# A change to a kernel

A Trainium2 kernel in Tile. Each change is traced through the code before it is run; then its result is given, and at the end why.

## The kernel

This version passes the check below. Parts that the changes do not touch are left out, as marked.

~~~python
import math
from contextlib import ExitStack
import numpy as np
import concourse.bass as bass
import concourse.tile as tile
from concourse import mybir
from concourse.masks import make_identity
F32 = mybir.dt.float32
I32 = mybir.dt.int32
U32 = mybir.dt.uint32
AF = mybir.ActivationFunctionType
ALU = mybir.AluOpType
AX = mybir.AxisListType
PSUM = bass.MemoryType.PSUM
DRAM = bass.MemoryType.DRAM
B = 16
S = 112
D = 256
T = B * S
SK = 375
CK = 125
NCH = SK // CK
G4 = 4
NG = B // G4
GC = G4 * S
NEG = -1.0e30
ALL_OFFSETS = list(range(41)) + [128, 96, 384]
OFFS = list(range(40, -1, -1)) + [96]
OFF_ROWS = [ALL_OFFSETS.index(o) for o in OFFS]
NOFF = len(OFFS)
PAD = 96
SKW = 152
class Kern:
    def __init__(self, ctx, tc, ins):
        self.tc, self.nc, self.ins = tc, tc.nc, ins
        nc = self.nc
        self.const = ctx.enter_context(tc.tile_pool(name="const", bufs=1))
        self.ps_pool = ctx.enter_context(tc.tile_pool(name="ps", bufs=8, space=PSUM))
        self.w_pool = ctx.enter_context(tc.tile_pool(name="w", bufs=6))
        self.bc_pool = ctx.enter_context(tc.tile_pool(name="bc", bufs=4))
        self.res_pool = ctx.enter_context(tc.tile_pool(name="res", bufs=1))
        self.dram = ctx.enter_context(tc.tile_pool(name="dram", bufs=1, space=DRAM))
# ... lines 43 to 56 left out
    def bank(self, name):
        return self.ps_pool.tile([128, 512], F32, tag="bank", name=name)
    def weight(self, name, k, n, src=None):
        t = self.w_pool.tile([128, 2048], F32, tag="w", name=f"w_{name}")
        v = t[:, : k * n].rearrange("p (k n) -> p k n", k=k)
        self.nc.sync.dma_start(out=v, in_=self.ins[name] if src is None else src)
        return v
    def brow(self, name, n=D):
        t = self.bc_pool.tile([128, 512], F32, tag="bc", name=f"bc_{name}")
# ... lines 66 to 70 left out
    def col(self, name):
        a, n = COL_AT[name]
        return self.cols_sb[:, a : a + n]
    def shp(self, name):
        a, n = SHAPE_AT[name]
        return self.shape_sb[:, a : a + n]
    def ev(self, out, in_):
        self.n_ev += 1
        if self.n_ev % 2:
            self.nc.vector.tensor_copy(out, in_)
        else:
            self.nc.scalar.copy(out, in_)
    def ev_affine(self, out, in_, scale, bias):
        self.n_ev += 1
        if self.n_ev % 2:
            self.nc.vector.tensor_scalar(out, in_, scale, bias, ALU.mult, ALU.add)
        else:
            self.nc.scalar.activation(out, in_, AF.Identity, bias=bias, scale=scale)
    def transpose(self, out, in_):
        k = in_.shape[0]
        self.nc.tensor.transpose(out, in_, self.ident[:k, :k])
    def mm(self, out, pairs):
        n = len(pairs)
        for i, (l, r) in enumerate(pairs):
            self.nc.tensor.matmul(out, lhsT=l, rhs=r, start=i == 0, stop=i == n - 1)
    def rstd(self, wk, var, eps, name):
        p, n = var.shape
# ... lines 98 to 102 left out
    def stats(self, wk, srcs, name):
        n, p = len(srcs), srcs[0].shape[0]
        st = wk.tile([128, 8, 6], F32, tag="bn_st", bufs=3, name=f"st_{name}")
        mv = wk.tile([128, 8, 2], F32, tag="bn_mv", bufs=3, name=f"mv_{name}")
        for i, s in enumerate(srcs):
            self.nc.vector.bn_stats(st[:p, i, :], s)
            self.nc.vector.bn_aggr(mv[:p, i, :], st[:p, i, :])
        return mv[:p, :n, :]
    def layer_norm(self, wk, src, name, xT=None, nat=None, g=None, b=None, store=None, bufs=2):
        for q in range(NG):
            self.ln_group(
                wk, src, q, name, None if xT is None else xT[:, :, q * GC : (q + 1) * GC],
                None if nat is None else nat[:, q * G4 : (q + 1) * G4, :], g, b, store, bufs,
            )
    def ln_group(self, wk, src, q, name, xT=None, nat=None, g=None, b=None, store=None, bufs=2):
        nc = self.nc
        bs = range(q * G4, (q + 1) * G4)
        mv = self.stats(wk, [src[:, i, :] for i in bs], f"{name}{q}")
        rs = self.rstd(wk, mv[:, :, 1], 1e-5, f"{name}{q}")
        xn = nat
        if nat is None:
            xn = wk.tile([S, G4, D], F32, tag="ln_xn", bufs=bufs, name=f"xn_{name}{q}")
        for j, i in enumerate(bs):
            nc.vector.tensor_scalar(xn[:, j, :], src[:, i, :], mv[:, j, 0:1], rs[:, j : j + 1], ALU.subtract, ALU.mult)
        if store is not None:
            store(q, xn)
        if xT is None:
            return
        for kk in range(2):
            ps = self.bank(f"lnT_{name}{q}{kk}")
            for j in range(G4):
                self.transpose(ps[:, j * S : (j + 1) * S], xn[:, j, kk * 128 : (kk + 1) * 128])
            if g is None:
                self.ev(xT[:, kk, :], ps[:, :GC])
            else:
# ... lines 138 to 149 stand in the diff
    shape[axis] = n
# ... lines 151 to 262 stand in the diff
    sq = wk.tile([128, 16, 64], F32, tag="l2_sq", bufs=1, name=f"sq_{name}")
    for n in range(2):
        nc.scalar.activation(sq[:p, n * 8 : n * 8 + 8, :], banks[n][:p, :].rearrange("p (h d) -> p h d", h=8), AF.Square)
    ss = wk.tile([128, 16], F32, tag="l2_ss", bufs=3, name=f"ss_{name}")
    nc.vector.tensor_reduce(ss[:p], sq[:p], AX.X, ALU.add)
    nm = wk.tile([128, 16], F32, tag="l2_nm", bufs=3, name=f"nm_{name}")
    nc.gpsimd.tensor_tensor(nm[:p], ss[:p], K.phalf[:p], ALU.pow)
    nc.vector.tensor_scalar(nm[:p], nm[:p], 1e-12, None, ALU.max)
    nc.vector.reciprocal(nm[:p], nm[:p])
    for n in range(2):
        nc.vector.tensor_tensor(
            out[:, n * 8 : n * 8 + 8, :],
            banks[n][:p, :].rearrange("p (h d) -> p h d", h=8),
            bcast(nm[:p, n * 8 : n * 8 + 8], 2, 64),
            ALU.mult,
        )
def l0_xattn(K):
    nc, tc = K.nc, K.tc
    wq, wkk, wv = (K.weight(f"L0x_{n}", 2, 1024) for n in ("wq", "wk", "wv"))
    wo = K.weight("L0x_wo", 8, D)
    w1 = K.weight("L0x_w1", 2, 1024)
    w2 = K.weight("L0x_w2", 8, D)
    g1, b1, g2, b2 = (K.col(f"L0x_{n}") for n in ("ln1_g", "ln1_b", "ln2_g", "ln2_b"))
    bo_bc, bm_bc = K.brow("L0x_bo"), K.brow("L0x_b2")
    with tc.tile_pool(name="l0x", bufs=1) as w_all:
        Q = w_all.tile([S, B, D], F32, name="Q")
        x1 = w_all.tile([S, B, D], F32, name="x1")
        with tc.tile_pool(name="l0x_a", bufs=2) as wk:
            qnT = wk.tile([128, 2, T], F32, bufs=1, name="qnT")
# ... lines 292 to 294 left out
            K.layer_norm(wk, K.x, "l0xa", nat=Q)
            K.layer_norm(wk, Q, "l0xb", xT=qnT, g=g1, b=b1)
            for b in range(B):
                nc.gpsimd.tensor_tensor(x1[:, b, :], Q[:, b, :], bo_bc[:S, :], ALU.add)
            for b in range(B):
                cx = wk.tile([CK, NCH, D], F32, tag="cx", bufs=3, name=f"cx{b}")
                nc.sync.dma_start(out=cx, in_=K.ins["ctx"][b].rearrange("(c p) d -> p c d", p=CK))
                mv = K.stats(wk, [cx[:, c, :] for c in range(NCH)], f"cx{b}")
                rs = K.rstd(wk, mv[:, :, 1], 1e-5, f"cx{b}")
                for c in range(NCH):
                    nc.vector.tensor_scalar(cx[:, c, :], cx[:, c, :], mv[:, c, 0:1], rs[:, c : c + 1], ALU.subtract, ALU.mult)
# ... lines 306 to 311 left out
                kn, vn = [], []
# ... lines 313 to 319 left out
                    v = wk.tile([CK, 1024], F32, tag="vn", bufs=4, name=f"vn{b}{c}")
# ... lines 321 to 341 left out
                qT = wk.tile([128, 8, S], F32, tag="qT", name=f"qT{b}")
                oT = wk.tile([128, 8, S], F32, tag="oT", name=f"oT{b}")
# ... lines 344 to 356 left out
        with tc.tile_pool(name="l0x_m", bufs=2) as wk:
# ... lines 358 to 372 left out
def top2(K, wk, vals, name):
# ... lines 374 to 380 left out
    pr = wk.tile([S, 2], F32, tag="t2_pr", name=f"pr_{name}")
# ... lines 382 to 388 left out
def l0_ffn(K):
    nc, tc = K.nc, K.tc
    V = nc.vector
# ... lines 392 to 399 left out
    with tc.tile_pool(name="l0f", bufs=2) as wk, tc.tile_pool(name="l0f1", bufs=1) as w1:
        cst = w1.tile([128, K.ins["l0f_cols"].shape[1]], F32, name="cst")
        nc.sync.dma_start(out=cst, in_=K.ins["l0f_cols"])
        def shp(name):
            lo, n = L0F_AT[name]
            return cst[:, lo : lo + n]
# ... lines 406 to 424 left out
        for h in range(NH):
            X = wk.tile([128, M4, 32], F32, tag="X", bufs=1, name=f"X{h}")
            OH = wk.tile([64, 4, M4, 2], F32, tag="OH", bufs=1, name=f"OH{h}")
            P = wk.tile([128, M4, 2], F32, tag="P", bufs=1, name=f"P{h}")
            for g in range(2):
                q = 2 * h + g
                xT = wk.tile([128, 2, GC], F32, tag="xT", name=f"xT{q}")
# ... lines 432 to 434 left out
                for r in range(4):
                    eng = nc.sync if r % 2 else nc.scalar
# ... lines 437 to 442 left out
                idx, pr = top2(K, wk, lgs, f"u{q}")
# ... lines 444 to 496 left out
            for r in range(2):
                idx, pr = top2(K, wk, lgs[:, r, :], f"d{h}{r}")
# ... lines 499 to 540 left out
def l1_attn(K):
# ... lines 542 to 545 left out
    with tc.tile_pool(name="l1a", bufs=2) as wk, tc.tile_pool(name="l1a1", bufs=1) as w1:
# ... lines 547 to 549 left out
        xT = w1.tile([128, 2, T], F32, name="xT")
        h = w1.tile([128, B, S], F32, name="h")
        K.layer_norm(wk, K.x, "l1a", xT=xT)
        for q in range(NG):
# ... lines 554 to 564 left out
            hq = h[:, q * G4 : (q + 1) * G4, :].rearrange("p b s -> p (b s)")
            nc.vector.scalar_tensor_tensor(hq, ps[:, :GC], K.col("L1a_Bb"), s2, ALU.add, ALU.mult)
        k = 1
        while k < S:
            for q in range(NG):
                hq = h[:, q * G4 : (q + 1) * G4, :]
# ... lines 571 to 596 left out
    K.nc.sync.dma_start(out=t, in_=K.ins["ctxT"][:, :, b * SK : (b + 1) * SK])
# ... lines 598 to 600 left out
    K.nc.sync.dma_start(out=mi, in_=K.ins["mask"][b])
# ... lines 602 to 604 left out
def softmax_rows(K, wk, banks, scale, neg, name):
# ... lines 606 to 608 left out
    mx = wk.tile([S, n], F32, tag="sm_mx", bufs=3, name=f"mx_{name}")
    sm = wk.tile([S, n], F32, tag="sm_sm", bufs=3, name=f"sm_{name}")
    for i, ps in enumerate(banks):
        if neg is None:
            nc.vector.tensor_reduce(mx[:, i : i + 1], ps[:S, :SK], AX.X, ALU.max)
        else:
            nc.vector.tensor_tensor_reduce(
                out=e[:, i, :], in0=ps[:S, :SK], in1=neg, scale=1.0, scalar=-3.0e38,
                op0=ALU.add, op1=ALU.max, accum_out=mx[:, i : i + 1],
            )
    nc.vector.tensor_scalar(mx, mx, -scale, None, ALU.mult)
    for i, ps in enumerate(banks):
        src = ps[:S, :SK] if neg is None else e[:, i, :]
        nc.scalar.activation(e[:, i, :], src, AF.Exp, bias=mx[:, i : i + 1], scale=scale, accum_out=sm[:, i : i + 1])
    nc.vector.reciprocal(sm, sm)
    return e, sm
HROW = 16
def head16(ap):
    return ap.rearrange("p (h d) -> p h d", h=16)
def head_block(t, g):
    return t[:, 4 * g : 4 * g + 4, :].rearrange("p h d -> p (h d)")
def padded_tiles(K, pool, shape, name, behind=None):
    ts = [pool.tile(shape + [16, 32], F32, tag=f"{name}{i}", name=f"{name}{i}") for i in range(2)]
    for t in ts:
        K.nc.gpsimd.memset(t, 0.0)
        if behind is not None:
            at = (slice(None),) * (len(shape) + 1) + (slice(HROW, HROW + 1),)
            K.nc.gpsimd.memset(t[at], behind)
    return ts
def add_output_bias(K, wk, wo, bv, bo, name):
    bb = wk.tile([128, 2, S], F32, tag="bv_b", bufs=1, name=f"bvb_{name}")
    K.nc.vector.tensor_copy(bb, bcast(bv, 2, S))
    ps = K.bank(f"bo_{name}")
    K.mm(ps[:S, :D], [(bb[:, kk, :], wo[:, kk, :]) for kk in range(2)])
    K.nc.vector.tensor_tensor(bo[:S], bo[:S], ps[:S, :D], ALU.add)
    for b in range(B):
        K.nc.gpsimd.tensor_tensor(K.x[:, b, :], K.x[:, b, :], bo[:S], ALU.add)
def score_banks(K, qT, kT, g, name):
    banks = [K.bank(f"ha_s{name}{g}{j}") for j in range(4)]
    for j in range(4):
        at = slice(32 * j, 32 * j + 32)
        K.nc.tensor.matmul(banks[j][:S, :SK], lhsT=qT[at, g, :], rhs=kT[at, g, :], start=True, stop=True)
    return banks
def head_values(K, po, vp, eT, c, g):
    for j in range(4):
        K.nc.tensor.matmul(
# ... lines 655 to 667 stand in the diff
    on = wk.tile([S, D], F32, tag="hf_on", name=f"hon_{name}")
    nc.vector.tensor_tensor(head16(on), pv[:, :, :16], bcast(rs, 2, 16), ALU.mult)
    ps = K.bank(f"hf_t{name}")
    for kk in range(2):
        K.transpose(ps[:, kk * S : (kk + 1) * S], on[:, kk * 128 : (kk + 1) * 128])
    o2 = wk.tile([128, 2, S], F32, tag="hf_o2", name=f"ho2_{name}")
# ... lines 674 to 680 stand in the diff
    while live:
        for i in list(live):
            try:
                last[i] = next(gens[i])
            except StopIteration:
                live.remove(i)
    return last
def l1_xattn(K):
    nc, tc = K.nc, K.tc
    wq, wkk, wv = (K.weight(f"L1x_{n}", 2, D) for n in ("wq", "wk", "wv"))
    with tc.tile_pool(name="l1x", bufs=2) as wk:
        xT = wk.tile([128, 2, T], F32, bufs=1, name="xT")
        K.layer_norm(wk, K.x, "l1x", xT=xT)
        for q in range(NG):
            qT = wk.tile([128, 2, GC], F32, tag="qT", name=f"qT{q}")
            for m in range(2):
                ps = K.bank(f"l1x_q{q}{m}")
                K.mm(ps[:, :GC], [(wq[:, kk, m * 128 : (m + 1) * 128], xT[:, kk, q * GC : (q + 1) * GC]) for kk in range(2)])
                K.ev(qT[:, m, :], ps[:, :GC])
            for i in range(G4):
# ... lines 701 to 703 left out
                kT = wk.tile([128, 2, SK], F32, tag="kT", name=f"kT{b}")
                v = wk.tile([CK, NCH, D], F32, tag="v", name=f"v{b}")
                for m in range(2):
                    ps = K.bank(f"l1x_k{b}{m}")
                    K.mm(ps[:, :SK], [(wkk[:, kk, m * 128 : (m + 1) * 128], cT[:, kk, :]) for kk in range(2)])
                    K.ev(kT[:, m, :], ps[:, :SK])
                for c in range(NCH):
                    ps = K.bank(f"l1x_v{b}{c}")
                    K.mm(ps[:CK, :D], [(cT[:, kk, c * CK : (c + 1) * CK], wv[:, kk, :]) for kk in range(2)])
                    K.ev(v[:, c, :], ps[:CK, :D])
                ps = K.bank(f"l1x_s{b}")
                K.mm(ps[:S, :SK], [(qT[:, kk, i * S : (i + 1) * S], kT[:, kk, :]) for kk in range(2)])
# ... lines 716 to 720 left out
                K.ev(eT, ps[:CK, : NCH * S].rearrange("p (c s) -> p c s", c=NCH))
# ... lines 722 to 724 left out
class Sorted:
    def __init__(self, K, pool, E, name):
        self.K, self.E, self.name = K, E, name
        self.NT = (2 * T + E * 127) // 128
        self.xd = K.dram.tile([T, D], F32, name=f"{name}_xd")
        self.ys = K.dram.tile([self.NT * 128, D], F32, name=f"{name}_ys")
        self.shapes = pool.tile([128, K.ins["sort_cols"].shape[1]], F32, name=f"{name}_shapes")
        K.nc.sync.dma_start(out=self.shapes, in_=K.ins["sort_cols"])
    def shp(self, name):
        a, n = SORT_AT[name]
        return self.shapes[:, a : a + n]
    def store_rows(self, q, xn):
        self.K.nc.sync.dma_start(out=self.xd[q * GC : (q + 1) * GC, :].rearrange("(b s) d -> s b d", b=G4), in_=xn)
    def place(self, pool, tmp, i8, pr):
        K, E, NT, nm = self.K, self.E, self.NT, self.name
        V = K.nc.vector
        self.pr = pr
# ... lines 742 to 762 left out
        st = tmp.tile([128, E, 14], F32, name=f"{nm}_st")
# ... lines 764 to 775 left out
        V.tensor_tensor(te, bcast(en, 1, NT), bcast(self.shp("tiles")[:, :NT], 2, E), ALU.is_le)
# ... lines 777 to 797 left out
        V.tensor_tensor(ot, bcast(sm[:, 1, :], 2, NT), bcast(self.shp("tiles")[:S, :NT], 1, 2 * B), ALU.is_equal)
        V.tensor_tensor(ot, ot, bcast(self.shp("token")[:S, :], 2, NT), ALU.mult)
        op = tmp.tile([S, 2 * B, 128], F32, name=f"{nm}_op")
        V.tensor_tensor(op, bcast(sm[:, 3, :], 2, 128), bcast(self.shp("rows")[:S, :], 1, 2 * B), ALU.is_equal)
        ps = K.bank(f"{nm}_list")
# ... lines 803 to 811 left out
        K, nm = self.K, self.name
# ... lines 813 to 816 left out
        ps = K.bank(f"{nm}_xT{t}")
        for kk in range(2):
            K.transpose(ps[:, kk * 128 : (kk + 1) * 128], xr[:, kk * 128 : (kk + 1) * 128])
        xT = wk.tile([128, 2, 128], F32, tag="so_xT", bufs=3, name=f"{nm}_xT{t}")
        K.ev(xT.rearrange("p k s -> p (k s)"), ps[:, :256])
        return xT
    def store(self, wk, t, ps, bias=None):
# ... lines 824 to 828 left out
        self.K.nc.sync.dma_start(out=self.ys[t * 128 : (t + 1) * 128, :], in_=y)
    def add(self, wk):
        K = self.K
# ... lines 832 to 860 left out
def l1_ffn(K):
    nc, tc = K.nc, K.tc
    wg = K.weight("L1f_wg", 2, 17)
    with tc.tile_pool(name="l1f", bufs=2) as wk, tc.tile_pool(name="l1f1", bufs=1) as w1:
        so = Sorted(K, w1, 16, "l1f")
        xT = w1.tile([128, 2, T], F32, name="xT")
        K.layer_norm(wk, K.x, "l1f", xT=xT, store=so.store_rows)
        ps = K.bank("l1f_lg")
# ... lines 869 to 872 left out
        mx = w1.tile([S, B], F32, name="mx")
# ... lines 874 to 882 left out
        i8, pr = top2_weights(K, w1, gt, True, "l1f")
# ... lines 884 to 914 left out
def l2_attn(K):
# ... lines 916 to 919 left out
    with tc.tile_pool(name="l2a", bufs=2) as wk, tc.tile_pool(name="l2a1", bufs=1) as w1:
# ... lines 921 to 924 left out
        for i in range(2):
            lefts.append(w1.tile([64, GC], F32, tag=f"left{i}", name=f"left{i}"))
            nc.gpsimd.memset(lefts[i], 0.0)
            nc.gpsimd.memset(lefts[i][:8, :], 1.0)
            rights.append(w1.tile([64, G4, 8, S], F32, tag=f"right{i}", name=f"right{i}"))
# ... lines 930 to 932 left out
            frs.append(w1.tile([S, 8, 64], F32, tag=f"fr{i}", name=f"fr{i}"))
# ... lines 934 to 936 left out
        xT = w1.tile([128, 2, T], F32, name="xT")
        K.layer_norm(wk, K.x, "l2a", nat=nat, xT=xT)
        def scores(q):
# ... lines 940 to 952 left out
            mx = wk.tile([8, G4], F32, tag="mx", name=f"mx{q}")
# ... lines 954 to 961 left out
        def attend(b):
# ... lines 963 to 968 left out
            po = K.bank(f"l2a_o{b}")
# ... lines 970 to 977 left out
            oT = wk.tile([128, 4, S], F32, tag="oT", name=f"oT{b}")
# ... lines 979 to 986 left out
            on = wk.tile([S, D], F32, tag="on", name=f"on{b}")
# ... lines 988 to 1006 left out
        ahead = None
# ... lines 1008 to 1020 left out
def l2_xattn(K):
# ... lines 1022 to 1024 left out
    wo = K.weight("L2x_wo", 2, D)
    with tc.tile_pool(name="l2x", bufs=2) as wk, tc.tile_pool(name="l2x1", bufs=1) as w1:
        vps = padded_tiles(K, w1, [CK, NCH], "vp", behind=1.0)
        kps = padded_tiles(K, w1, [CK, NCH], "kp")
        qps = padded_tiles(K, w1, [S], "qp")
        xT = w1.tile([128, 2, T], F32, name="xT")
        K.layer_norm(wk, K.x, "l2x", xT=xT, bufs=1)
        add_output_bias(K, wk, wo, K.col("L2x_vb"), K.brow("L2x_bo"), "l2x")
        for kk in range(2):
# ... lines 1034 to 1036 left out
        def project(b):
            cT = load_context(K, wk, b)
            kv = wk.tile([CK, NCH, 2, D], F32, tag="kv", name=f"kv{b}")
            kp, vp, qp = kps[b % 2], vps[b % 2], qps[b % 2]
            for c in range(NCH):
                ps = K.bank(f"l2x_kv{b}{c}")
                K.mm(ps[:CK, :], [(cT[:, kk, c * CK : (c + 1) * CK], wkv[:, kk, :]) for kk in range(2)])
                nc.vector.tensor_tensor(kv[:, c].rearrange("p f d -> p (f d)"), ps[:CK, :], bkv[:CK], ALU.add)
            yield
            ps = K.bank(f"l2x_q{b}")
            K.mm(ps[:S, :D], [(xT[:, kk, b * S : (b + 1) * S], wq[:, kk, :]) for kk in range(2)])
            qn = wk.tile([S, D], F32, tag="qn", name=f"qn{b}")
            nc.vector.tensor_tensor(qn, ps[:S, :D], bq[:S], ALU.add)
            mq = K.stats(wk, [qn], f"l2x_q{b}")
            rq = K.rstd(wk, mq[:, :, 1], 1e-6, f"l2x_q{b}")
            mv = K.stats(wk, [kv[:, c, f, :] for c in range(NCH) for f in range(2)], f"l2x_kv{b}")
            rs = K.rstd(wk, mv[:, :, 1], 1e-6, f"l2x_kv{b}")
            nc.vector.tensor_scalar(qp[:, :, :16], head16(qn), mq[:, 0, 0:1], rq[:, 0:1], ALU.subtract, ALU.mult)
            for c in range(NCH):
                for f, (t, eng) in enumerate(((kp, nc.vector), (vp, nc.gpsimd))):
                    i = 2 * c + f
                    eng.tensor_scalar(t[:, c, :, :16], head16(kv[:, c, f, :]), mv[:, i, 0:1], rs[:, i : i + 1], ALU.subtract, ALU.mult)
            yield
            ps = K.bank(f"l2x_qT{b}")
            qT = wk.tile([128, 4, S], F32, tag="qT", name=f"qT{b}")
            for g in range(4):
                K.transpose(ps[:, g * S : (g + 1) * S], head_block(qp, g))
            for g in range(4):
                nc.scalar.activation(qT[:, g, :], ps[:, g * S : (g + 1) * S], AF.Identity, bias=qb[:, g : g + 1], scale=qs[:, g : g + 1])
            kT = wk.tile([128, 4, SK], F32, tag="kT", name=f"kT{b}")
            for g in range(4):
                ps = K.bank(f"l2x_kT{b}{g}")
                for c in range(NCH):
                    K.transpose(ps[:, c * CK : (c + 1) * CK], head_block(kp[:, c], g))
                nc.scalar.activation(kT[:, g, :], ps[:, :SK], AF.Identity, bias=kb[:, g : g + 1], scale=ks[:, g : g + 1])
                if g % 2:
                    yield
            yield qT, kT, vp, load_mask(K, wk, b)
# ... lines 1075 to 1080 left out
                mx = wk.tile([S, 2, 4], F32, tag="mx", bufs=3, name=f"mx{b}{g}")
# ... lines 1082 to 1111 left out
def l2_ffn(K):
    nc, tc = K.nc, K.tc
    wr = K.weight("L2f_wr", 2, 8)
    with tc.tile_pool(name="l2f", bufs=2) as wk, tc.tile_pool(name="l2f1", bufs=1) as w1:
# ... lines 1116 to 1119 left out
        with tc.tile_pool(name="l2f_r", bufs=1) as wr1:
            xT = wr1.tile([128, 2, T], F32, name="xT")
# ... lines 1122 to 1128 left out
            i8, pr = top2_weights(K, w1, lgs, False, "l2f")
# ... lines 1130 to 1158 left out
def l3_generate(K, pool, wg):
    nc = K.nc
    K.l3w, K.l3b = {}, {}
# ... lines 1162 to 1169 left out
        K.l3w[n] = pool.tile([128, k, m], F32, tag=f"l3w_{n}", name=f"l3w_{n}")
    K.l3b["col"] = pool.tile([128, 12], F32, tag="l3b_col", name="l3b_col")
    for n in ("ca", "cp", "cm"):
        K.l3b[n] = pool.tile([128, D], F32, tag=f"l3b_{n}", name=f"l3b_{n}")
    cc = K.col("L3a_bcol").rearrange("p (f n) -> p f n", f=4)
    tmp = wg.tile([128, 12], F32, tag="tmpc", name="l3tmpc")
    for lo, hi, n in ((0, 4, "ca"), (4, 12, "cf")):
        combine(K.l3b["col"][:, lo:hi], [cc[:, i, lo:hi] for i in range(4)], K.col(f"L3a_{n}_Wl_b"), tmp[:, lo:hi])
    for n in ("ca", "cp", "cm"):
        yield
        st = wg.tile([128, 4, 512], F32, tag="st", name=f"str_{n}")
# ... lines 1181 to 1184 left out
    for n, k, m in L3A_W:
        flat = K.l3w[n].rearrange("p k n -> p (k n)")
        for lo in range(0, k * m, 512):
            yield
            st = wg.tile([128, 4, 512], F32, tag="st", name=f"st_{n}{lo}")
# ... lines 1190 to 1192 left out
def l3_attn(K):
    nc, tc = K.nc, K.tc
    ws, bias = K.l3w, K.l3b
    with tc.tile_pool(name="l3a", bufs=2) as wk, tc.tile_pool(name="l3a1", bufs=1) as w1:
# ... lines 1197 to 1200 left out
        vps = [w1.tile([S, 16, 32], F32, tag=f"vp{i}", name=f"vp{i}") for i in range(2)]
# ... lines 1202 to 1208 left out
            nc.vector.tensor_scalar(qb[:, p, :], bias["col"][:, 0:2], par[:, p : p + 1], None, ALU.mult)
        hT, qz, kT = {}, {}, {}
        def project(q):
            at = slice(q * G4, (q + 1) * G4)
            K.ln_group(wk, K.x, q, "l3aa", nat=hs[:, at, :])
            yield
            hT[q] = wk.tile([128, 2, GC], F32, tag="hT", name=f"hT{q}")
            K.ln_group(wk, hs, q, "l3ab", xT=hT[q], g=K.col("L3a_ln1_g"), b=K.col("L3a_ln1_b"))
            for b in range(q * G4, (q + 1) * G4):
                nc.gpsimd.tensor_tensor(hs[:, b, :], hs[:, b, :], bias["cp"][:S], ALU.add)
            yield
            qz[q] = wk.tile([128, 2, 2, GC], F32, tag="qz", name=f"qz{q}")
            kT[q] = wk.tile([128, 2, GC], F32, tag="kT", name=f"kT{q}")
            for m in range(4):
                ps = K.bank(f"l3a_qk{q}{m}")
                K.mm(ps[:, :GC], [(ws["ca"][:, kk, m * 128 : (m + 1) * 128], hT[q][:, kk, :]) for kk in range(2)])
                if m < 2:
                    nc.vector.tensor_scalar(qz[q][:, 0, m, :], ps[:, :GC], par[:, 0:1], qb[:, 0, m : m + 1], ALU.mult, ALU.add)
                    nc.scalar.activation(qz[q][:, 1, m, :], ps[:, :GC], AF.Identity, bias=qb[:, 1, m : m + 1], scale=par[:, 1:2])
                else:
                    nc.scalar.activation(kT[q][:, m - 2, :], ps[:, :GC], AF.Identity, bias=bias["col"][:, m : m + 1])
                yield
        es, pos = {}, {}
        def weights(b, hf):
# ... lines 1233 to 1243 left out
            for u, ps in enumerate(banks):
                pv = ps[:S, :GC].rearrange("p (h s) -> p h s", h=4)
                nc.vector.copy_predicated(pv, bcast(tri, 1, 4), low.rearrange("p (h s) -> p h s", h=4))
                mx = wk.tile([S, 2, 4], F32, tag="mx", bufs=4, name=f"mx{b}{hf}{u}")
# ... lines 1248 to 1253 left out
        def values(b, hf):
            q, i = divmod(b, G4)
            vp = vps[b % 2]
# ... lines 1257 to 1295 left out
        for k, (b, hf) in enumerate(units):
# ... lines 1297 to 1311 left out
def l3_xattn(K):
    nc, tc = K.nc, K.tc
    wq, wkk, wv = (K.weight(f"L3x_{n}", 2, m) for n, m in (("wq", 512), ("wk", 512), ("wv", D)))
    wo = K.weight("L3x_wo", 2, D)
    bq, bk = K.col("L3x_bq"), K.col("L3x_bk")
    with tc.tile_pool(name="l3x", bufs=2) as wk, tc.tile_pool(name="l3x1", bufs=1) as w1:
        vps = padded_tiles(K, w1, [CK, NCH], "vp", behind=1.0)
        shifts = padded_tiles(K, w1, [S], "shift")
        xT = w1.tile([128, 2, T], F32, name="xT")
# ... lines 1321 to 1323 left out
        def first(b):
            q, i = divmod(b, G4)
            if i == 0:
                qTs[q] = wk.tile([128, 4, GC], F32, tag="qT", name=f"qT{q}")
# ... lines 1328 to 1331 left out
            qT = qTs[q][:, :, i * S : (i + 1) * S]
            cT = load_context(K, wk, b)
            kT = wk.tile([128, 4, SK], F32, tag="kT", name=f"kT{b}")
            vp = vps[b % 2]
# ... lines 1336 to 1341 left out
            mx = wk.tile([S, 16], F32, tag="mx", name=f"mx{b}")
# ... lines 1343 to 1358 left out
        def second(b, q2, kT, vp):
            po = K.bank(f"l3x_o{b}")
# ... lines 1361 to 1388 left out
def l3_ffn(K):
    nc, tc = K.nc, K.tc
    with tc.tile_pool(name="l3f_w", bufs=2) as wt:
        ones = wt.tile([128, 128], F32, name="ones")
        nc.vector.memset(ones, 1.0)
        def ternary(name, k, n):
# ... lines 1395 to 1397 left out
            nc.vector.tensor_reduce(sm[:, 0:16], wf.rearrange("p (a c) -> p a c", a=16), AX.X, ALU.add, apply_absolute_value=True)
            nc.vector.tensor_reduce(sm[:, 16:17], sm[:, 0:16], AX.X, ALU.add)
# ... lines 1400 to 1404 left out
            lo = wt.tile([128, 2048], F32, tag="lo", name=f"lo_{name}")
            nc.vector.tensor_scalar(lo, wf, sm[:, 19:20], None, ALU.is_lt)
            nc.vector.scalar_tensor_tensor(wf, wf, sm[:, 18:19], lo, ALU.is_gt, ALU.subtract)
# ... lines 1408 to 1410 left out
    with tc.tile_pool(name="l3f", bufs=2) as wk, tc.tile_pool(name="l3f1", bufs=1) as w1:
        xT = w1.tile([128, 2, T], F32, name="xT")
        K.layer_norm(wk, K.x, "l3f", xT=xT)
        lw, lb = K.col("L3f_ln_w"), K.col("L3f_ln_b")
        for q in range(NG):
            hn = wk.tile([S, G4, 1024], F32, tag="hn", name=f"hn{q}")
            for i in range(G4):
                b = q * G4 + i
                st = wk.tile([S, 2, 6], F32, tag="st", name=f"st{b}")
                mv = wk.tile([S, 2], F32, tag="mv", name=f"mv{b}")
                for n in range(2):
# ... lines 1422 to 1424 left out
                    nc.vector.bn_stats(st[:, n, :], hn[:, i, n * 512 : (n + 1) * 512])
                nc.vector.bn_aggr(mv, st)
                rs = K.rstd(wk, mv[:, 1:2], 1e-5, f"l3f{b}")
                nc.vector.tensor_scalar(hn[:, i, :], hn[:, i, :], mv[:, 0:1], rs, ALU.subtract, ALU.mult)
# ... lines 1429 to 1434 left out
            for i in range(G4):
                ps = K.bank(f"l3f_o{q}{i}")
                K.mm(ps[:S, :D], [(hT[:, m, i * S : (i + 1) * S], wpj[:, m, :]) for m in range(8)])
                K.add_to_x(q * G4 + i, ps[:S, :D])
PHASES = [l0_attn, l0_xattn, l0_ffn, l1_attn, l1_xattn, l1_ffn, l2_attn, l2_xattn, l2_ffn, l3_attn, l3_xattn, l3_ffn]
ROWS = []
COL_AT = {}
SHAPE_AT = {}
SORT_AT = {}
L0F_AT = {}
def lay_w(w):
    w = np.asarray(w)
    o, i = w.shape
# ... lines 1448 to 1458 stand in the diff
    p[:, :16] = w.reshape(16, 16, -1)
    return lay_w(p.reshape(512, -1))
def lay_heads_col(v, behind=0.0):
    p = np.zeros((16, 32), np.float32)
    p[:, :16] = np.asarray(v).reshape(16, 16)
    p[:, HROW] = behind
    return lay_col(p.reshape(-1))
def layout(x):
    f = np.float32
    a = {}
    ROWS.clear()
    COL_AT.clear()
# ... lines 1471 to 1473 left out
    rows, cols, shapes, sorts, l0f = [], [], [], [], []
    def row(name, v):
        ROWS.append(name)
        rows.append(np.asarray(v).reshape(1, D))
    def col(name, v):
        COL_AT[name] = (sum(c.shape[1] for c in cols), v.shape[1])
        cols.append(v)
    def shape(name, v, at=SHAPE_AT, to=shapes):
        full = np.zeros((128, v.shape[1]), f)
        full[: v.shape[0]] = v
        at[name] = (sum(c.shape[1] for c in to), v.shape[1])
        to.append(full)
    def sort(name, v):
        shape(name, v, SORT_AT, sorts)
    a["x"] = np.asarray(x["x"])
# ... lines 1489 to 1499 stand in the diff
        a[f"L0x_{n}"] = lay_w(np.asarray(x[f"L0_xattn_{n}"]).T)
    for n in ("wo", "w2"):
        a[f"L0x_{n}"] = lay_w(np.asarray(x[f"L0_xattn_{n}"]).T)
    for n in ("ln1_g", "ln1_b", "ln2_g", "ln2_b", "b1"):
        col(f"L0x_{n}", lay_col(x[f"L0_xattn_{n}"]))
    row("L0x_bo", x["L0_xattn_bo"])
    row("L0x_b2", x["L0_xattn_b2"])
    p = "L0_ffn_"
    a["L0f_wup"] = lay_w(x[p + "W_up"])
    w = np.tile(np.asarray(x[p + "W_down"]).reshape(64, 64, 64).transpose(1, 2, 0), (2, 1, 1))
    for i in range(2):
        a[f"L0f_wdown{i}"] = np.ascontiguousarray(w[:, i * 32 : (i + 1) * 32, :])
    for n in "AB":
        t = [np.asarray(x[p + f"{n}_{d}"]).reshape(64, 2048) for d in ("up", "down")]
        a[f"L0f_tab{n}"] = np.ascontiguousarray(np.concatenate(t))[:, None]
    col("L0f_sup", np.tile(np.asarray(x[p + "scale_up"])[None], (128, 1)))
    col("L0f_sdown", np.tile(np.asarray(x[p + "scale_down"])[None], (128, 1)))
    n_, p_ = np.arange(112)[:, None], np.arange(128)[None]
    for name, v in (
        ("ones", np.ones((128, 128), f)),
        ("expert", np.arange(128)[:, None] % 64),
        ("perm4", n_ == np.arange(112)[None] % 28 * 4 + np.arange(112)[None] // 28),
        ("mod4", n_ % 4 == p_ // 32),
        ("fourth", n_ // 4 == np.arange(28)[None]),
        ("bup", np.tile(np.asarray(x[p + "bias_up"]).reshape(64, 64), (2, 1))),
        ("bdown", np.tile(np.asarray(x[p + "bias_down"]).reshape(32, 32), (4, 1))),
    ):
        shape(name, v.astype(f), L0F_AT, l0f)
    p = "L1_attn_"
    a["L1a_s1"], a["L1a_s2"], a["L1a_b"] = lay_w(x[p + "s_w1"]), lay_w(x[p + "s_w2"]), lay_w(x[p + "B_w"])
    a["L1a_c"], a["L1a_d"], a["L1a_g"] = lay_w(x[p + "C_w"]), lay_w(x[p + "D_w"]), lay_w(x[p + "g_w"])
    A = np.asarray(x[p + "A"])
    a["L1a_A"] = np.ascontiguousarray(np.stack([A, A.T], 1))
    for n, m in (("sb1", "s_b1"), ("sb2", "s_b2"), ("Bb", "B_b")):
        col(f"L1a_{n}", lay_col(x[p + m]))
    for n, m in (("Cb", "C_b"), ("Db", "D_b"), ("gb", "g_b")):
        row(f"L1a_{n}", x[p + m])
    a["ctxT"] = np.ascontiguousarray(np.asarray(x["ctx_1024"]).reshape(B * SK, 2, 128).transpose(2, 1, 0))
    a["mask"] = np.asarray(x["mask_BxSxS2_ik0"])
    for n in "qkv":
        a[f"L1x_w{n}"] = lay_w(x[f"L1_xattn_W{n}"])
    p = "L1_ffn_"
    a["L1f_wg"] = lay_w(np.concatenate([np.asarray(x[p + "Wg"]), np.asarray(x[p + "Wsg"])]))
    a["L1f_sgate"], a["L1f_sup"], a["L1f_sdown"] = (lay_w(x[p + n]) for n in ("Ws_gate", "Ws_up", "Ws_down"))
    a["L1f_e"] = np.stack([
        np.concatenate([lay_w(x[p + "We_gate"][e]), lay_w(x[p + "We_up"][e]), lay_w(x[p + "We_down"][e]).reshape(128, 2, 128)], 1)
        for e in range(16)
    ])
    shape("iota16", np.tile(np.arange(16, dtype=f)[None], (128, 1)))
    p = "L2_attn_"
    a["L2a_wlr"] = lay_w(np.concatenate([np.asarray(x[p + "Wl"]), np.asarray(x[p + "Wr"])]))
# ... lines 1551 to 1579 left out
    sort("rows", np.tile(np.arange(128, dtype=f)[None], (128, 1)))
    sort("tiles", np.tile(np.arange(44, dtype=f)[None], (128, 1)))
# ... lines 1582 to 1588 left out
    bias = {n: [np.asarray(v) for v in (x[p + n + "_sub_b"][0], x[p + n + "_sub_b"][1], x[p + n + "_W_b"], x[p + n + "_B_b"])] for n in ("ca", "cp", "cf", "cm")}
# ... lines 1590 to 1616 left out
def program(tc, ins, out, phases):
    with ExitStack() as ctx:
        K = Kern(ctx, tc, ins)
# ... lines 1620 to 1622 left out
        for phase in phases:
            if phase in (l2_ffn, l3_attn) and not hasattr(K, "l3pool"):
# ... lines 1625 to 1627 left out
                if phase is l3_attn:
                    with tc.tile_pool(name="l3g", bufs=2) as wg:
# ... lines 1630 to 1635 left out
def kernel(**inputs):
# ... lines 1637 to 1639 left out
    arrays, ins = {}, {}
    for name, v in layout(inputs).items():
        arrays[f"in_{name}"] = v
        ins[name] = nc.dram_tensor(f"in_{name}", v.shape, mybir.dt.from_np(v.dtype), kind="ExternalInput").ap()
# ... lines 1644 to 1647 left out
~~~

## The check

Each version is built for the chip and then run in the instruction-level simulator with its race detector on. The run must end, and the outputs must be finite and agree with the reference within bounds. A version can fail by a data race, a semaphore race, a deadlock, NaN or inf, wrong values, a read of memory that it has not written, or a refusal by the build. The simulator fills memory that was never written with NaN and refuses most reads of bytes that still belong to an earlier tile. Tile gives a tile its slot at its first write; tiles of one tag take their slots in the order in which the code first writes them, while other ready work may be reordered; a deadlock over slots is found when the kernel is built.

## Change 1, to the kernel above

~~~diff
--- before.py
+++ after.py
@@ -138,12 +138,6 @@
                 self.ev_affine(xT[:, kk, :], ps[:, :GC], g[:, kk : kk + 1], b[:, kk : kk + 1])
     def add_to_x(self, b, ps):
         self.nc.vector.tensor_tensor(self.x[:, b, :], self.x[:, b, :], ps, ALU.add)
-    def heads_out(self, wk, po, w, name):
-        oT = wk.tile([128, GC], F32, tag="ho_oT", bufs=2, name=f"hoT_{name}")
-        self.ev(oT, po[:, :GC])
-        pj = self.bank(f"ho_{name}")
-        self.mm(pj[:S, :D], [(oT[:, hq * S : (hq + 1) * S], w[:, hq, :]) for hq in range(4)])
-        return pj[:S, :D]
 def bcast(ap, axis, n):
     a = ap.unsqueeze(axis)
     shape = list(a.shape)
@@ -151,112 +145,130 @@
     return a.to_broadcast(shape)
 def l0_attn(K):
     nc, tc = K.nc, K.tc
+    V = nc.vector
     wqkv = [K.weight(f"L0a_qkv{kk}", 1, 768) for kk in range(2)]
-    wout = K.weight("L0a_out", 4, D)
-    skew = K.dram.tile([2, 64, S * (SKW + 1)], F32, name="skew")
+    wout = K.weight("L0a_out", 2, D)
+    NB = (NOFF + 7) // 8
+    slots = [K.dram.tile([16, S * (SKW + 1)], F32, name=f"skew{i}") for i in range(4)]
     with tc.tile_pool(name="l0a", bufs=2) as wk, tc.tile_pool(name="l0a1", bufs=1) as w1:
-        zero = w1.tile([128, 1071], F32, name="zero")
-        nc.vector.memset(zero, 0.0)
-        nc.scalar.dma_start(
-            out=skew.rearrange("s n e -> (s n) e").rearrange("p (r e) -> p r e", r=16),
-            in_=bcast(zero, 1, 16),
-        )
+        zero = w1.tile([112, 2448], F32, name="zero")
+        V.memset(zero, 0.0)
+        for slot in slots:
+            nc.scalar.dma_start(out=slot.rearrange("n (r e) -> (n r) e", r=7), in_=zero)
         ew = w1.tile([128, NOFF], F32, name="ew")
-        nc.vector.tensor_scalar(ew, K.col("L0a_embed"), 1.0, 0.25, ALU.add, ALU.mult)
-        R = w1.tile([128, 2, NOFF, 32], F32, name="R")
-        head = K.shp("head16x2").rearrange("p (f h) -> p f h", f=2)
+        V.tensor_scalar(ew, K.col("L0a_embed"), 1.0, 0.25, ALU.add, ALU.mult)
+        R = w1.tile([128, 2, NOFF // 2, 2, 32], F32, name="R")
+        head = K.shp("head16x4").rearrange("p (f x h) -> p f x h", f=2, x=2)
         for hf in range(2):
-            nc.vector.tensor_tensor(R[:, hf], bcast(ew, 2, 32), bcast(head[:, hf, :], 1, NOFF), ALU.mult)
+            for x in range(2):
+                e = ew.rearrange("p (a x) -> p a x", x=2)[:, :, x]
+                V.tensor_tensor(R[:, hf, :, x, :], bcast(e, 2, 32), bcast(head[:, hf, x, :], 1, NOFF // 2), ALU.mult)
         bias = w1.tile([S, 16, NOFF], F32, name="bias")
         nc.sync.dma_start(out=bias, in_=K.ins["L0a_pos"].to_broadcast([S, 16, NOFF]))
-        nc.vector.tensor_tensor(bias, bias, bcast(K.shp("band")[:S, :], 1, 16), ALU.add)
-        gain = w1.tile([S, 16], F32, name="gain")
-        nc.sync.dma_start(out=gain, in_=K.ins["L0a_gain"].to_broadcast([S, 16]))
-        xT = w1.tile([128, 2, T], F32, name="xT")
-        K.layer_norm(wk, K.x, "l0a", xT=xT)
-        for q in range(NG):
-            qT = wk.tile([128, 2, GC], F32, tag="qT", name=f"qT{q}")
-            kp = wk.tile([128, 2, G4, PAD + S], F32, tag="kp", name=f"kp{q}")
-            vn = wk.tile([S, G4, 16, 32], F32, tag="vn", bufs=1, name=f"vn{q}")
-            nc.gpsimd.memset(kp[:, :, :, :PAD], 0.0)
-            nc.gpsimd.memset(vn[:, :, :, 16:], 0.0)
+        V.tensor_tensor(bias, bias, bcast(K.shp("band")[:S, :], 1, 16), ALU.add)
+        for kk in range(2):
+            V.tensor_scalar(wout[:, kk, :], wout[:, kk, :], K.col("L0a_gain")[:, kk : kk + 1], None, ALU.mult)
+        vps = padded_tiles(K, w1, [S], "vp", behind=1.0)
+        prs = [w1.tile([128, 2, G4, S], F32, tag=f"pr{i}", name=f"pr{i}") for i in range(4)]
+        for t in prs:
+            nc.gpsimd.memset(t, 0.0)
+        xT, qT, kT, sT = {}, {}, {}, {}
+        def project(q):
+            xT[q] = wk.tile([128, 2, GC], F32, tag="xT", bufs=3, name=f"xT{q}")
+            K.ln_group(wk, K.x, q, "l0a", xT=xT[q])
+            yield
+            qT[q] = wk.tile([128, 2, G4, S], F32, tag="qT", name=f"qT{q}")
+            kT[q] = wk.tile([128, 2, G4, S], F32, tag="kT", name=f"kT{q}")
             for m in range(4):
                 ps = K.bank(f"l0a_qk{q}{m}")
-                K.mm(ps[:, :GC], [(wqkv[kk][:, 0, m * 128 : (m + 1) * 128], xT[:, kk, q * GC : (q + 1) * GC]) for kk in range(2)])
-                if m < 2:
-                    K.ev(qT[:, m, :], ps[:, :GC])
-                else:
-                    K.ev(kp[:, m - 2, :, PAD:], ps[:, :GC].rearrange("p (b s) -> p b s", b=G4))
-            for i in range(G4):
-                c = (q * G4 + i) * S
-                ps = K.bank(f"l0a_v{q}{i}")
-                K.mm(ps[:S, :D], [(xT[:, kk, c : c + S], wqkv[kk][:, 0, 512:768]) for kk in range(2)])
-                K.ev(vn[:, i, :, :16], ps[:S, :D].rearrange("p (h d) -> p h d", h=16))
-            sT = wk.tile([128, 11, GC], F32, tag="sT", bufs=1, name=f"sT{q}")
-            for c in range(11):
-                npq = min(4, NOFF - 4 * c)
-                ps = K.bank(f"l0a_s{q}{c}")
-                prs = []
-                for hf in range(2):
-                    for pi in range(npq):
-                        p = 4 * c + pi
-                        off = OFFS[p]
-                        pr = wk.tile([128, G4, S], F32, tag="pr", bufs=6, name=f"pr{q}_{p}_{hf}")
-                        eng = nc.gpsimd if (2 * p + hf) % 3 == 2 else nc.vector
-                        eng.tensor_tensor(pr, qT[:, hf, :].rearrange("p (b s) -> p b s", b=G4), kp[:, hf, :, PAD - off : PAD - off + S], ALU.mult)
-                        nc.tensor.matmul(
-                            ps[32 * pi : 32 * pi + 32, :GC],
-                            lhsT=R[:, hf, p, :],
-                            rhs=pr.rearrange("p b s -> p (b s)"),
-                            start=hf == 0,
-                            stop=hf == 1,
-                        )
-                K.ev(sT[: 32 * npq, c, :], ps[: 32 * npq, :GC])
-            sc = wk.tile([S, G4, 16, NOFF], F32, tag="sc", bufs=1, name=f"sc{q}")
-            for i in range(G4):
-                for c4 in range(0, 11, 4):
-                    ps = K.bank(f"l0a_st{q}{i}{c4}")
-                    for c in range(c4, min(c4 + 4, 11)):
-                        npq = min(4, NOFF - 4 * c)
-                        K.transpose(ps[:S, (c - c4) * 128 : (c - c4) * 128 + 32 * npq], sT[: 32 * npq, c, i * S : (i + 1) * S])
-                    lo, hi = 4 * c4, min(4 * c4 + 16, NOFF)
-                    nc.vector.tensor_tensor(
-                        sc[:, i, :, lo:hi],
-                        ps[:S, : 32 * (hi - lo)].rearrange("p (o h) -> p h o", h=32)[:, :16, :],
-                        bias[:, :, lo:hi],
-                        ALU.add,
+                K.mm(ps[:, :GC], [(wqkv[kk][:, 0, m * 128 : (m + 1) * 128], xT[q][:, kk, :]) for kk in range(2)])
+                nc.scalar.copy((qT if m < 2 else kT)[q][:, m % 2].rearrange("p b s -> p (b s)"), ps[:, :GC])
+                yield
+        def products(q, c):
+            if c == 0:
+                sT[q] = wk.tile([128, NB, GC], F32, tag="sT", name=f"sT{q}")
+            n = min(8, NOFF - 8 * c)
+            ps = K.bank(f"l0a_s{q}{c}")
+            for p in range(8 * c, 8 * c + n):
+                off, pi = OFFS[p], (p - 8 * c) // 2
+                V.tensor_tensor(prs[p % 4][:, :, :, off:], qT[q][:, :, :, off:], kT[q][:, :, :, : S - off], ALU.mult)
+                if p % 2 == 0:
+                    continue
+                for k in range(4):
+                    x, hf = divmod(k, 2)
+                    nc.tensor.matmul(
+                        ps[32 * pi : 32 * pi + 32, :GC], lhsT=R[:, hf, p // 2, x, :],
+                        rhs=prs[(p - 1 + x) % 4][:, hf].rearrange("p b s -> p (b s)"), start=k == 0, stop=k == 3,
                     )
-            sv = sc.rearrange("p b h o -> p (b h) o")
-            mx = wk.tile([S, G4 * 16], F32, tag="mx", name=f"mx{q}")
-            nc.vector.tensor_reduce(mx, sv, AX.X, ALU.max)
-            nc.vector.tensor_tensor(sv, sv, bcast(mx, 2, NOFF), ALU.subtract)
-            nc.scalar.activation(sv, sv, AF.Exp)
-            rg = wk.tile([S, G4, 16], F32, tag="rg", name=f"rg{q}")
-            rgf = rg.rearrange("p b h -> p (b h)")
-            nc.vector.tensor_reduce(rgf, sv, AX.X, ALU.add)
-            nc.vector.reciprocal(rgf, rgf)
-            nc.vector.tensor_tensor(rg, rg, bcast(gain, 1, G4), ALU.mult)
-            nc.vector.tensor_tensor(sv, sv, bcast(rgf, 2, NOFF), ALU.mult)
-            slot = skew[q % 2]
+            nc.scalar.copy(sT[q][: 16 * n, c, :], ps[: 16 * n, :GC])
+        def finish(b):
+            q, i = divmod(b, G4)
+            sc = wk.tile([S, 16, NOFF], F32, tag="sc", name=f"sc{b}")
+            st = []
+            for c4 in range(0, NB, 4):
+                ps = K.bank(f"l0a_st{b}{c4}")
+                for c in range(c4, min(c4 + 4, NB)):
+                    n = 16 * min(8, NOFF - 8 * c)
+                    K.transpose(ps[:S, (c - c4) * 128 : (c - c4) * 128 + n], sT[q][:n, c, i * S : (i + 1) * S])
+                st.append(ps)
+            yield
+            for c4, ps in zip(range(0, NB, 4), st):
+                lo, hi = 8 * c4, min(8 * c4 + 32, NOFF)
+                V.tensor_tensor(sc[:, :, lo:hi], ps[:S, : 16 * (hi - lo)].rearrange("p (o h) -> p h o", h=16), bias[:, :, lo:hi], ALU.add)
+            mx = wk.tile([S, 16], F32, tag="mx", name=f"mx{b}")
+            V.tensor_reduce(mx, sc, AX.X, ALU.max)
+            V.tensor_tensor(sc, sc, bcast(mx, 2, NOFF), ALU.subtract)
+            nc.scalar.activation(sc, sc, AF.Exp)
+            slot = slots[b % 4]
             diag = slot.rearrange("n (t c) -> t n c", c=SKW + 1)
             with nc.allow_non_contiguous_dma(reason="one offset apart from the band"):
-                nc.sync.dma_start(out=diag[:, :, 0:41], in_=sv[:, :, 0:41])
-                nc.sync.dma_start(out=diag[PAD - 1 : S - 1, :, SKW - 55 : SKW - 54], in_=sv[PAD:S, :, 41:42])
+                nc.sync.dma_start(out=diag[:, :, 0:41], in_=sc[:, :, 0:41])
+                nc.sync.dma_start(out=diag[PAD - 1 : S - 1, :, SKW - 55 : SKW - 54], in_=sc[PAD:S, :, 41:42])
             rows = slot[:, : S * SKW].rearrange("n (t c) -> t n c", c=SKW)
-            for i in range(G4):
-                b = q * G4 + i
-                po = K.bank(f"l0a_o{b}")
-                for hq in range(4):
-                    a = wk.tile([S, 4, S], F32, tag="a", bufs=3, name=f"a{b}_{hq}")
-                    nc.sync.dma_start(out=a, in_=rows[:, i * 16 + hq * 4 : i * 16 + hq * 4 + 4, 40:])
-                    ps = K.bank(f"l0a_t{b}{hq}")
-                    for h in range(4):
-                        K.transpose(ps[:S, h * S : (h + 1) * S], a[:, h, :])
-                    aT = wk.tile([S, 4, S], F32, tag="aT", name=f"aT{b}_{hq}")
-                    K.ev(aT, ps[:S, :GC].rearrange("p (h s) -> p h s", h=4))
-                    for h in range(4):
-                        K.mm(po[32 * h : 32 * h + 32, hq * S : (hq + 1) * S], [(vn[:, i, hq * 4 + h, :], aT[:, h, :])])
-                K.add_to_x(b, K.heads_out(wk, po, wout, f"l0a{b}"))
+            a = wk.tile([S, 16, S], F32, tag="a", name=f"a{b}")
+            for g in range(0, 16, 8):
+                nc.sync.dma_start(out=a[:, g : g + 8], in_=rows[:, g : g + 8, 40:])
+            vp = vps[b % 2]
+            ps = K.bank(f"l0a_v{b}")
+            K.mm(ps[:S, :D], [(xT[q][:, kk, i * S : (i + 1) * S], wqkv[kk][:, 0, 512:768]) for kk in range(2)])
+            nc.scalar.copy(vp[:, :, :16], head16(ps[:S, :D]))
+            yield
+            po = K.bank(f"l0a_o{b}")
+            for g in range(4):
+                ps = K.bank(f"l0a_t{b}{g}")
+                for h in range(4):
+                    K.transpose(ps[:S, h * S : (h + 1) * S], a[:, 4 * g + h, :])
+                aT = wk.tile([S, 4, S], F32, tag="aT", name=f"aT{b}_{g}")
+                nc.scalar.copy(aT.rearrange("p h s -> p (h s)"), ps[:S, :GC])
+                for j in range(4):
+                    K.mm(po[32 * j : 32 * j + 32, g * S : (g + 1) * S], [(vp[:, 4 * g + j, :], aT[:, j, :])])
+            yield from heads_steps(K, wk, po, wout, K.x[:, b, :], f"l0a{b}")
+        zip_steps(project(0))
+        blocks = [(q, c) for q in range(NG) for c in range(NB)]
+        todo, pending, k = [], [], 0
+        ahead = iter(())
+        while k < len(blocks) or todo or pending:
+            third = pending.pop(0)[0] if pending and pending[0][1] + (2 if k < len(blocks) else 1) <= k else None
+            first = finish(todo.pop(0)) if todo else None
+            for g in (third, first):
+                if g is not None:
+                    next(g)
+            if k < len(blocks):
+                q, c = blocks[k]
+                if c == 0:
+                    ahead = project(q + 1) if q + 1 < NG else iter(())
+                products(q, c)
+                next(ahead, None)
+                if c == NB - 1:
+                    todo += range(q * G4, (q + 1) * G4)
+            if third is not None:
+                next(third)
+            if first is not None:
+                next(first)
+                pending.append((first, k))
+            if third is not None:
+                zip_steps(third)
+            k += 1
 def l2_normalise(K, wk, banks, out, name):
     nc = K.nc
     p = out.shape[0]
@@ -655,13 +667,14 @@
             po[32 * j : 32 * j + 32, g * S : (g + 1) * S], lhsT=vp[:, c, 4 * g + j, :], rhs=eT[:, j, :],
             start=c == 0 and g == 0, stop=c == NCH - 1 and g == 3,
         )
-def heads_finish(K, wk, po, wo, into, name):
+def heads_steps(K, wk, po, wo, into, name):
     nc = K.nc
     oT = wk.tile([128, 4, S], F32, tag="hf_oT", name=f"hoT_{name}")
     nc.scalar.copy(oT.rearrange("p g s -> p (g s)"), po[:, :GC])
     ps = K.bank(f"hf_n{name}")
     for g in range(4):
         K.transpose(ps[:S, g * 128 : (g + 1) * 128], oT[:, g, :])
+    yield
     pv = ps[:S, :].rearrange("p (h d) -> p h d", h=16)
     rs = wk.tile([S, 16], F32, tag="hf_rs", name=f"hrs_{name}")
     nc.vector.reciprocal(rs, pv[:, :, HROW])
@@ -674,7 +687,11 @@
     nc.scalar.copy(o2.rearrange("p k s -> p (k s)"), ps[:, : 2 * S])
     ps = K.bank(f"hf_w{name}")
     K.mm(ps[:S, :D], [(o2[:, kk, :], wo[:, kk, :]) for kk in range(2)])
+    yield
     nc.vector.tensor_tensor(into, into, ps[:S, :D], ALU.add)
+def heads_finish(K, wk, po, wo, into, name):
+    for _ in heads_steps(K, wk, po, wo, into, name):
+        pass
 def zip_steps(*gens):
     last = [None] * len(gens)
     live = list(range(len(gens)))
@@ -1448,11 +1465,6 @@
     return np.ascontiguousarray(w.T.reshape(i // 128, 128, o).transpose(1, 0, 2))
 def lay_col(v):
     return np.asarray(v).reshape(-1, 128).T
-def lay_heads_out(w):
-    w = np.asarray(w)
-    p = np.zeros((4, 4, 32, w.shape[1]), w.dtype)
-    p[:, :, :16] = w.reshape(4, 4, 16, -1)
-    return np.ascontiguousarray(p.reshape(4, 128, -1).transpose(1, 0, 2))
 def lay_heads_in(w):
     w = np.asarray(w)
     p = np.zeros((16, 32, w.shape[1]), w.dtype)
@@ -1489,11 +1501,12 @@
     w = lay_w(np.asarray(x["L0_attn_w_qkv"]).T)
     for kk in range(2):
         a[f"L0a_qkv{kk}"] = np.ascontiguousarray(w[:, kk : kk + 1, :])
-    a["L0a_out"] = lay_heads_out(x["L0_attn_w_out"])
+    a["L0a_out"] = lay_w(np.asarray(x["L0_attn_w_out"]).T)
     a["L0a_pos"] = np.ascontiguousarray(np.asarray(x["L0_attn_pos_bias"])[OFF_ROWS].T)[None]
-    a["L0a_gain"] = np.asarray(x["L0_attn_if_gain"])[None]
+    col("L0a_gain", lay_col(np.repeat(np.asarray(x["L0_attn_if_gain"]), 16)))
     col("L0a_embed", np.tile(np.asarray(x["L0_attn_scale_embed"])[OFF_ROWS].T, (8, 1)))
-    shape("head16x2", (np.arange(128)[:, None] // 16 + 8 * (np.arange(64) // 32)[None] == (np.arange(64) % 32)[None]).astype(f))
+    c = np.arange(128)[None]
+    shape("head16x4", (np.arange(128)[:, None] // 16 + 8 * (c // 64) + 16 * (c // 32 % 2) == c % 32).astype(f))
     shape("band", np.where(np.arange(S)[:, None] >= np.array(OFFS)[None], 0.0, NEG).astype(f))
     a["ctx"] = np.asarray(x["ctx_1024"])
     for n in ("wq", "wk", "wv", "w1"):
~~~

### Trace

1. Hunks in order.
   - `heads_out` is deleted.
   - `l0_attn` is rewritten. New buffers are four DRAM `slots`, `zero` [112,2448], R [128,2,21,2,32], persistent `prs` x4, and `vps`. Tags xT (3 buffers) and qT, kT, sT, sc, a, aT (2 each) are per group or batch. PSUM stays on tag "bank" (8).
   - `heads_finish` becomes the generator `heads_steps`, with a draining wrapper.
   - `lay_heads_out` is deleted.
   - In layout, `L0a_out` uses `lay_w`, the gain becomes a column, and `head16x4` replaces `head16x2`.

2. Output weights. The old layout took rows as (4,4,16), so the matrix is [in, out]. `lay_w(w.T)` transposes back and gives [p,k,n] = w[128k+p, n]. `K.weight("L0a_out", 2, D)` matches that, and so does `wo[:, kk, :]` with `o2`. The gain repeats each head 16 times and `lay_col` makes [128,2], so row 128kk+p gets the gain of head (128kk+p)//16. Scaling the rows of `wout` by a [128,1] operand equals the old multiplication of the weights.

3. Head selector and R. NOFF=42, so NB=6 and NOFF//2=21. Column c = 64f+32x+h is one where p//16+8f+16x == h, which puts head p//16+8f at output row 16x+head. `ew` split as (a x) gives ew[2a+x]; both inputs and the output slice are [128,21,32].

4. `products`. For c=0, p=0 (off 40) and p=1 (off 39) go to prs[0] and prs[1]. At p=1, k=0..3 gives x=0,0,1,1, reading prs[0], prs[0], prs[1], prs[1] with R index p//2=0. Rows 0..31 become 16·(local p)+head. At p=7, pi=3 and rows 96..127 are written. The last trip, c=5, has n=2: p=40 and 41, rows 0..31, and `sT[q][: 16 * n]` copies exactly 32. Each quadrant's four-matmul group closes before another starts there. The Trainium skill's PSUM page makes `first_mm` clear one bank over only the quadrants written, so the other quadrants keep their sums.

5. Are the columns below `off` in `prs` a hazard? Only `off:` is written. p=41 (off 96) lands in prs[1], over p=37 (off 3), so columns 3..95 hold old products. The next group's p=0 finds p=40's full row. These values are finite: they are old products, and columns that no product has written yet hold the memset's zeros. `band` adds NEG for each t < off, which swallows them in fp32, and Exp gives zero.

6. `finish` unpacking. The transposes place c=0..3 in bank one (512 columns) and c=4 (128) plus c=5 (32) in bank two. The adds use lo,hi = 0,32 and 32,42, so 512 and 160 columns. The view `(o h)` with h=16 agrees with row 16·p+head. Each add has one PSUM input.

7. Skew buffer. 112·153 = 17136 = 7·2448, and 16·7 = 112 partitions, so `zero` covers every slot. Element 153t+j is row t, column t+j in pitch 152; from column 40, s = t-(40-j). For offset 96, (t-1)·153+97 = 152t+t-56, hence s = t-96. The largest column is 151. A later batch rewrites the same positions, so the remaining zeros stay valid. `slots[b % 4]` reuses tracked tiles, and Tile adds the DMA waits.

8. Could the four `slots` share one buffer, since they carry no explicit tag in a pool of bufs=1? Each has its own name, `skew{i}`. The default tag is the tile's name, normally taken from the variable; the unseen part is how an explicit `name` feeds it. `xd` and `ys` also come from this pool with only a name, but they are distinct variables and do not settle the list case. This stays a residual risk.

9. Normalisation. `padded_tiles(..., behind=1.0)` sets column 16 of each 32-wide head to one; the copy writes only `:16`. The row of `po` at 32j+16 is then the sum of the exponentials. `heads_steps` takes the reciprocal of `pv[:, :, HROW]`, after four transposes fill all 512 columns. A row's maximum contributes one, so no sum is zero. In `po`, single start/stop matmuls fill disjoint columns; clearing bits does not erase earlier data.

10. Loop by hand. There are 24 blocks. At k=5 todo receives b=0..3; at k=6 `first` is b=0 and runs to its second yield. At k=8 b=0 becomes `third`. Its first `next` reads a and vp and runs to the first yield of `heads_steps`, before `first` (b=2) writes `a` and `vps[0]` later in the same trip. So two buffers suffice. For the tail, b=12 starts at k=24 and finishes at k=25; b=15 starts at 27 and finishes at 28. `project` has five yields and gets up to six `next` calls, so qT and kT for q+1 are complete before block c=0 of q+1.

11. Bank pressure. Open at once can be hf_n of `third`, two st banks of `first`, one products bank and one qk bank: five. The st banks close at the second `next(first)`. While hf_w is open, at most st and l0a_v join it. Eight slots leave room. sT[q] is last read at k=6q+9, and sT[q+2] is first written at 6q+12. xT[q+3] is also not written before xT[q]'s last value matmul.

12. Legality and space. The in-place x update is on Vector with one PSUM input. GPSIMD touches only SBUF. The `prs` product has kk and batch dims that fold into one stride, leaving two free dims. Phase pools: old about 32292+91648 bytes, new about 41832+85760, a growth near 3.7 KB plus 264 B of constants. The full total needs left-out constants and cannot be formed; `l0_xattn` prints about 99 KB with several tiles hidden. Other users of the deleted helpers would lie in left-out lines.

13. Weighing. Indices, masks, layout and generator order all close. The riskiest new access is the partial write of persistent `prs`; `V.tensor_tensor(bias, bias, bcast(K.shp("band")...` closes it. The untagged slots and the unseen space total remain as smaller doubts. The forecast is a pass.

Verdict before the run: it passes the check (chance of passing: 82 in 100).

### Result

The version passed the check. It also gave the right result on a Trainium2 chip.

## Why change 1 passed

A near version deadlocked:

~~~text
DeadlockException: Deadlock detected!
Tile w_L0x_wo_2326 (needed by I-2327, InstDMACopy from kernel.py::62) is waiting for a slot of tag 'w' of pool 'w' (bufs=6); all of that tag's slots are held by w_L0a_out_94, w_L0a_qkv0_90, w_L0a_qkv1_92, w_L0x_wk_2322, w_L0x_wq_2320, w_L0x_wv_2324.
Tile bc_L2a_gamma_14793 (needed by I-14794, InstDMACopy from kernel.py::67) is waiting for a slot of tag 'bc' of pool 'bc' (bufs=4); all of that tag's slots are held by bc_L0x_b2_2334, bc_L0x_bo_2332, bc_L1a_Cb_11360, bc_L1a_gb_11364.
[cut]
~~~

From that version to this one:

~~~diff
--- before.py
+++ after.py
@@ -175,5 +175,5 @@
         xT, qT, kT, sT = {}, {}, {}, {}
         def project(q):
-            xT[q] = wk.tile([128, 2, GC], F32, tag="xT", name=f"xT{q}")
+            xT[q] = wk.tile([128, 2, GC], F32, tag="xT", bufs=3, name=f"xT{q}")
             K.ln_group(wk, K.x, q, "l0a", xT=xT[q])
             yield
~~~

The scores run ahead of the value products, so `xT` could most easily have broken. `next(ahead)` first writes `xT[q+1]` at trip 6q, so `xT[2]` comes at k=6. `finish(b)` reads `xT[q][:, kk, i * S : (i + 1) * S]` for batches 0 to 3 at trips 6 to 9, after that write in code order. Three group tiles are therefore live, and `tag="xT", bufs=3` holds them; `xT[3]` follows at k=12, after `xT[0]`'s last read at k=9.

The near version had the pool's two buffers. Its printed message shows `w_L0a_qkv0_90`, `w_L0a_qkv1_92` and `w_L0a_out_94` still held, so l0_attn never ended; the `bc` wait is downstream. The printed part does not name `xT`.

Likely cycle: `xT[2]` waits for `xT[0]`. The two `lnT` banks wait to be copied into `xT[2]`, and the first `l0a_qk` bank of group 2 at k=7 waits for it. The `l0a_v` bank of batch 1 stands behind that bank in tag order, yet its matmul must run to free `xT[0]`. The rule comes from the checker: one tag's tiles are first written in code order, and slot deadlocks are found in the build.

The trace in hindsight. The forecast was right. Step 11 decided it: "xT[q+3] is also not written before xT[q]'s last value matmul". The trips behind it are 6q+12 against 6q+9, which the step gave only for `sT`; it did not say that two `xT` buffers would fail. Step 13 ranked the partial `prs` write as riskiest; the near version's failure points to `xT` lifetimes instead. Recounts hold: 24 blocks, 17136 = 7·2448, five banks, growth 127592 − 123940 = 3652 bytes. Step 8's tag doubt rested on a guess about defaults, and steps 12 and 13 left space and deleted helpers to lines left out; the pass settles that none of these fails here. The chip run also gave the right result.

To carry over. When a change pipelines stages across groups, count for each tag the trip of a tile's last read against the first write of the tile that reuses its slot, including late readers in a later stage. If the write comes first in code order, check whether PSUM banks of the same order stand between it and that read.
